# A change to a kernel

A Trainium2 kernel in raw Bass for eight cores. Each change is traced through the code before it is run; then its result is given, and at the end why.

## The inputs

From the reference program:

~~~python
kernel_name = 'mk_metaformer_d2_conv_nchw128_8f74b1'
~~~

The reference program's inputs, by name, type and shape, before any split over the cores:

~~~text
x: float32 [16, 128, 28, 28]
L0_conv_W: float32 [128, 128, 3, 3]
L0_ffn_sigma: float32 [16]
L0_ffn_phi: float32 [4096, 16]
L0_ffn_M_u: float32 [4, 3, 128, 128]
L0_ffn_M_phi_plus: float32 [4, 16, 128, 128]
L0_ffn_M_phi_minus: float32 [4, 16, 128, 128]
L0_ffn_log_weights: float32 [4]
L0_ffn_gumbel: float32 [4]
L1_conv_weights: float32 [128, 128, 3, 3]
L1_conv_bias: float32 [128]
L1_ffn_gate_w: float32 [64, 128]
L1_ffn_gate_b: float32 [64]
L1_ffn_weight1: float32 [64, 129, 512]
L1_ffn_weight2: float32 [64, 513, 128]
~~~

## The kernel

This version passes the check below. Parts that the changes do not touch are left out, as marked.

~~~python
from contextlib import ExitStack
import concourse.bass as bass
from concourse import mybir
F32 = mybir.dt.float32
BF16 = mybir.dt.bfloat16
ALU = mybir.AluOpType
ACT = mybir.ActivationFunctionType
AX_X = mybir.AxisListType.X
CORES = 8
IMAGES = 16
B, C, H, W = IMAGES // CORES, 128, 28, 28
T = H * W
HALF = T // 2
ROWS = H // 2
# ... lines 15 to 18 left out
RG = 32
HOLD_START, HOLD_NORM, HOLD_MAX, HOLD_TURN = 9, 4, 17, 5
STRIPS = 4
STRIP = HALF // STRIPS
GROUPS = 4
PER_GROUP = C // GROUPS
SLOT_SETS = 4
N_OPT, K_F, N_LAG = 4, 16, 3
FRACS = (1, 2, 4, 8)
NF = T // 2
PT, PN = 98, T // 2 // 98
SLOTS = 128 // K_F
MAT_PART = (0, 1, 2, 0, 1, 2, 0, 1)
HAT_PART = (0, 0, 0, 1, 1, 1, 2, 2)
# ... lines 33 to 37 left out
QUAD = 4
CHUNK_QUADS = (13, 12, 12, 12, 13, 12, 12, 12)
# ... lines 40 to 44 left out
YR = 2 * B * 2 * QUAD
E, HID, O = 64, 512, 128
HC = HID // 128
TT, NT = 112, T // 112
EG = E // GROUPS
TE = 4
TSTEPS = EG // TE
# ... lines 52 to 65 left out
class Tile:
    def __init__(self, j, tap, merged):
# ... lines 68 to 70 left out
        self.cols = slice(int(self.dx == 0), W - int(self.dx == 2))
# ... lines 72 to 82 left out
PIECE_STEPS = STEPS // PIECES
# ... lines 84 to 107 left out
def act_runs():
    on = {(t.j, t.tap, g) for tiles in DISTANCE_STEPS[:PIECE_STEPS] for g, t in enumerate(tiles) if t.on_act}
    runs = []
    for j, tap, g in sorted(on):
        if (j, tap, g - 1) not in on:
# ... lines 113 to 115 left out
            runs.append((j, tap, slice(g, stop)))
    return runs
class Mem:
    def __init__(self, nc, ctx, tag):
        self.nc, self.ctx, self.tag = nc, ctx, tag
    def sb(self, name, shape, dt=F32, side="left"):
        return self.ctx.enter_context(self.nc.sbuf_tensor(f"{self.tag}_{name}", shape, dt, side=side))
# ... lines 123 to 128 left out
    def sems(self, names):
        return [self.sem(s) for s in names.split()]
def cols(h):
    return slice(h * HALF, (h + 1) * HALF)
def strip(i):
    return slice(i * STRIP, (i + 1) * STRIP)
def grid(ap):
    return ap.rearrange("p (h w) -> p h w", w=W)
def frame_inner(xpad):
    def inner(q):
        b, h = divmod(q, 2)
        return xpad[:, b, 1 + ROWS * h:1 + ROWS * (h + 1), 1:W + 1]
    return inner
def quarter(x, first=0):
    def at(q):
        b, h = divmod(q, 2)
        return x[:, b, first + h * HALF:first + (h + 1) * HALF]
    return at
def hold_clock(pe, const, bank, n):
    for _ in range(n):
        pe.matmul(bank[:, 0:C], const["mean"][:], const["mean"][:], start=True, stop=True)
class Norm:
    def __init__(self, nc, ctx, tag, const, eps, stat, source, inner, room=None):
        m = Mem(nc, ctx, tag)
        self.const, self.eps, self.stat, self.source, self.inner = const, eps, stat, source, inner
# ... lines 154 to 158 left out
        self.mean_ok, self.centred, self.squared, self.var_ok, self.sd_ok, self.rs_ok, self.spread, self.normed = m.sems(
            "mean_ok centred squared var_ok sd_ok rs_ok spread normed")
    def pe_means(self, pe, image_in=None):
        for q in range(QUARTERS):
            if image_in and q % 2 == 0:
                pe.wait_ge(*image_in[q // 2])
            pe.matmul(self.stat[q][:, 0:HALF], self.const["mean"][:], self.source(q), start=True, stop=True).then_inc(self.mean_ok, 1)
    def pe_variances(self, pe):
        for q in range(QUARTERS):
            pe.wait_ge(self.squared, q + 1)
            for i in range(STRIPS):
                mm = pe.matmul(self.stat[0][RG * q:RG * (q + 1), 0:STRIP], self.const["gather"][:, RG - 1 - i:2 * RG - 1 - i],
                               self.sq[:, q, strip(i)], start=(i == 0), stop=(i == STRIPS - 1))
        mm.then_inc(self.var_ok, 1)
        hold_clock(pe, self.const, self.stat[QUARTERS - 1], HOLD_NORM)
    def pe_spreads(self, pe):
        pe.wait_ge(self.rs_ok, 1)
        for i in range(STRIPS):
            for q in range(QUARTERS):
                rows = slice(RG * q, RG * (q + 1))
                mm = pe.matmul(self.stat[q][:, strip(i)], self.const["spread"][rows, i], self.sd[rows], start=True, stop=True)
                if i == STRIPS - 1:
                    mm.then_inc(self.spread, 1)
# ... lines 182 to 185 left out
    def act_roots(self, act):
        act.wait_ge(self.var_ok, 1)
        act.activation(self.sd, self.stat[0][:, 0:STRIP], ACT.Sqrt, bias=self.const["eps"][:, self.eps:self.eps + 1])\
           .then_inc(self.sd_ok, 1)
    def dve_centre(self, dve):
        for q in range(QUARTERS):
            dve.wait_ge(self.mean_ok, q + 1)
            dve.tensor_tensor(self.inner(q), grid(self.source(q)), grid(self.stat[q][:, 0:HALF]), ALU.subtract).then_inc(self.centred, 1)
    def dve_scale(self, dve):
        for q in range(QUARTERS):
            dve.wait_ge(self.spread, q + 1)
            dve.tensor_tensor(self.inner(q), self.inner(q), grid(self.stat[q][:, 0:HALF]), ALU.mult).then_inc(self.normed, 1)
# ... lines 198 to 200 left out
def layer0_distance(nc, dram, const, gates, x, fp, parts_stored):
    wts, hard, sig = gates["wts"], gates["hard"], gates["sig"]
    with ExitStack() as ctx:
        m = Mem(nc, ctx, "a")
        z = m.sb("z", [128, B, 1 + T + 1])
# ... lines 206 to 209 left out
        signed_sum = m.sb("signed_sum", [128, C])
        edge_sum = m.sb("edge_sum", [RG, C])
        edges = m.sb("edges", [RG, T])
        sides = m.sb("sides", [RG, 4])
        selectors = m.sb("selectors", [128, PER_GROUP * PER_GROUP])
        signed_all = m.sb("signed_all", [128, 1])
        ones = m.sb("ones", [128, C])
        row3 = m.sb("row3", [128, B, T])
        box = m.sb("box", [128, B, T])
        diff = m.sb("diff", [128, SLOT_SETS, GROUPS, B, T])
# ... lines 220 to 225 left out
        phi = m.sb("phi", [PT, 2, PN, RG])
        dft = m.sb("dft", [PT, 2, T])
        norm = Norm(nc, ctx, "an", const, 0, fp, quarter(x), lambda q: grid(quarter(z, 1)(q)))
        strips = dft[:], norm.sq[0:PT].rearrange("p (a h) t -> p a (h t)", a=2)
        acc = m.banks("acc", QUARTERS)
        w_in, ident_in, small_in, cand_in, const_ok, cleared, spread_ok = m.sems(
            "w_in ident_in small_in cand_in const_ok cleared spread_ok")
        x_in = m.sems("x_in0 x_in1")
        step, gate_neg, exp_ok, sig_ok, framed, ones_ok, neg_ok, tables_ok = m.sems(
            "step gate_neg exp_ok sig_ok framed ones_ok neg_ok tables_ok")
        sum_copied, summed, phi_in, signs_ok, constants_ok, constants_taken, act_tile, dve_tile, set_free = m.sems(
            "sum_copied summed phi_in signs_ok constants_ok constants_taken act_tile dve_tile set_free")
        SIGNED, SIGN_SUMS = 1, 2 + GROUPS
        combined, cut = m.sems("combined cut")
        strip_in = m.sems("strip_in0 strip_in1")
        strip_used, edges_ok = m.sems("strip_used edges_ok")
        EDGES_DONE = 9
        block = ctx.enter_context(nc.Block())
        FILTERS = {FILTER_STEP + FILTER_EVERY * i: i for i in range(PN)}
        def image(t):
            return z[:, :, 1:1 + T].rearrange("p b (h w) -> p b h w", w=W)[
# ... lines 247 to 252 left out
        def _(sp):
# ... lines 254 to 257 left out
            sp.dma_start(const["ident"][:], dram["ident"]).then_inc(ident_in, 16)
            sp.dma_start(w[:], dram["w0"]).then_inc(w_in, 16)
            def load_strip(i):
# ... lines 261 to 264 left out
                sp.dma_start(strips[i % 2], dram["dft"][:, :, i]).then_inc(strip_in[i % 2], 16)
            sp.dma_start(phi[:], dram["phi"]).then_inc(phi_in, 16)
            for piece in range(PIECES):
                part = slice(piece * PIECE, (piece + 1) * PIECE)
# ... lines 269 to 271 left out
                if piece == 0:
                    for i in range(PN):
# ... lines 274 to 279 left out
        def _(pool):
            pool.memset(z[:, :, 0:1], 0.0).then_inc(framed, 1)
            pool.memset(z[:, :, T + 1:T + 2], 0.0).then_inc(framed, 1)
# ... lines 283 to 292 left out
        def _(act):
# ... lines 294 to 302 left out
            for n, tiles in enumerate(DISTANCE_STEPS):
                piece, at = divmod(n, PIECE_STEPS)
                if at in CUT_AT:
                    part = CUT_AT[at]
# ... lines 307 to 309 left out
                    act.activation(mpart[:, part], ab[:], ACT.Copy).then_inc(cut, 1)
                if n == SUMS_STEP - 1:
                    act.activation(row3[:], z[:, :, 1:1 + T], ACT.Copy).then_inc(sum_copied, 1)
                if n == SUMS_STEP + 2:
                    act.wait_ge(summed, 2)
                    act.activation(box[:], row3[:], ACT.Copy).then_inc(sum_copied, 1)
# ... lines 316 to 325 left out
        def _(dve):
# ... lines 327 to 331 left out
            dve.memset(const["mean"][:], 1.0 / C).then_inc(const_ok, 1)
            dve.memset(const["eps"][:, 0:1], EPS_C)
            dve.memset(const["eps"][:, 1:2], EPS_T)
            dve.memset(const["gather"][:], 0.0).then_inc(cleared, 1)
            dve.wait_ge(cleared, 1)
            dve.memset(const["gather"][:, RG - 1:RG], 1.0 / C).then_inc(const_ok, 1)
            dve.wait_ge(small_in, 48)
            then(dve.tensor_tensor(soft[:], logw[:], gum[:], ALU.add))
            then(dve.tensor_reduce(col[:, 0:1], soft[:], AX_X, ALU.max))
            dve.tensor_scalar(col[:, 1:2], col[:, 0:1], -1.0, None, ALU.mult).then_inc(gate_neg, 1)
            norm.dve_centre(dve)
            dve.wait_ge(ident_in, 16)
            for q in range(QUARTERS):
                rows = slice(RG * q, RG * (q + 1))
                dve.tensor_copy(const["spread"][rows], const["ident"][rows, RG * q:RG * q + STRIPS, None].to_broadcast([RG, STRIPS, C]))\
                   .then_inc(spread_ok, 1)
            dve.wait_ge(w_in, 16)
            dve.tensor_scalar(neg[:], w[:], -1.0, None, ALU.mult).then_inc(neg_ok, 1)
            norm.dve_invert(dve)
            dve.wait_ge(exp_ok, 1)
            then(dve.tensor_reduce(col[:, 2:3], soft[:], AX_X, ALU.add))
            then(dve.reciprocal(col[:, 3:4], col[:, 2:3]))
            then(dve.tensor_scalar(soft[:], soft[:], col[:, 3:4], None, ALU.mult))
            norm.dve_scale(dve)
            def gate_step(i):
# ... lines 357 to 360 left out
                elif i <= N_OPT:
                    then(dve.tensor_tensor(hard[:, i - 1:i], same[:, i - 1:i], col[:, 5:6], ALU.mult))
                    then(dve.tensor_tensor(col[:, 5:6], col[:, 5:6], hard[:, i - 1:i], ALU.subtract))
                else:
                    then(dve.tensor_tensor(wts[:], hard[:], soft[:], ALU.subtract))
                    then(dve.tensor_tensor(wts[:], wts[:], soft[:], ALU.add))
            def sum_step(i):
                if i < 2:
                    dve.wait_ge(sum_copied, 1)
                    dst = row3[:].rearrange("p b (h w) -> p b h w", w=W)
                    src = z[:, :, 1:1 + T].rearrange("p b (h w) -> p b h w", w=W)
                    to, of = (slice(1, W), slice(0, W - 1)) if i == 0 else (slice(0, W - 1), slice(1, W))
                    to, of = dst[:, :, :, to], src[:, :, :, of]
                else:
                    dve.wait_ge(sum_copied, 2)
                    to, of = (slice(W, T), slice(0, T - W)) if i == 2 else (slice(0, T - W), slice(W, T))
                    to, of = box[:, :, to], row3[:, :, of]
                if i % 2:
                    dve.wait_ge(summed, i)
                dve.tensor_tensor(to, to, of, ALU.add).then_inc(summed, 1)
            def edges_step(i):
                table = edges[:].rearrange("r (h w) -> r h w", w=W)
                taps = const["ident"][0:RG, 0:TAPS].rearrange("r (y x) -> r y x", x=3)
                if i == 0:
                    dve.memset(edges[:], 0.0).then_inc(edges_ok, 1)
                    for k, its in enumerate((taps[:, 0, :], taps[:, 2, :], taps[:, :, 0], taps[:, :, 2])):
                        dve.tensor_reduce(sides[:, k:k + 1], its, AX_X, ALU.add).then_inc(edges_ok, 1)
# ... lines 388 to 395 left out
            def signs_step(g):
                if g == 0:
                    dve.wait_ge(tables_ok, 4)
                    dve.tensor_tensor(signed[:], signed[:], w[:], ALU.mult).then_inc(signs_ok, 1)
                    dve.wait_ge(signs_ok, SIGNED)
                    dve.tensor_scalar(over[:], signed[:], 0.0, None, ALU.max).then_inc(signs_ok, 1)
                dve.tensor_reduce(signed_sum[:, g * PER_GROUP:(g + 1) * PER_GROUP], signed[:, :, :, g], AX_X, ALU.add).then_inc(signs_ok, 1)
            def matrix_step(piece, i):
# ... lines 404 to 408 left out
                if i == 0:
                    v = dve.tensor_scalar(total[:], cand[:, 0], wts[:, 0:1], None, ALU.mult)
                elif i < N_OPT:
                    v = dve.scalar_tensor_tensor(total[:].rearrange("p a c -> p (a c)"), cand[:, i].rearrange("p a c -> p (a c)"),
                                                 wts[:, i:i + 1], total[:].rearrange("p a c -> p (a c)"), ALU.mult, ALU.add)
                elif i == N_OPT:
                    if piece:
                        dve.wait_ge(cut, 3 * piece)
                    dve.tensor_tensor(ab[:, 0], total[:, 0], total[:, 1], ALU.add)
                    v = dve.tensor_tensor(ab[:, 1], total[:, 0], total[:, 1], ALU.subtract)
                else:
                    part = i - N_OPT - 1
                    dve.wait_ge(cut, 3 * piece + part + 1)
                    v = dve.tensor_tensor(ab[:], ab[:], mpart[:, part], ALU.subtract)
# ... lines 423 to 425 left out
            for n, tiles in enumerate(DISTANCE_STEPS):
# ... lines 427 to 432 left out
                for _, g in mine:
# ... lines 434 to 437 left out
                    else:
                        dve.tensor_scalar(tile(n, g), z[:, :, t.dx:t.dx + T], scalar, None, ALU.max).then_inc(dve_tile, 1)
                    done += 1
                    made[g] = done
                for alone, g in mine:
                    if not alone:
# ... lines 444 to 446 left out
                        under = tile(n, g)[:, :, W:T]
                        dve.scalar_tensor_tensor(under, z[:, :, dx:dx + T - W], w[:, t.j, t.merged, g:g + 1], under, ALU.max, ALU.add)\
# ... lines 449 to 458 left out
                if n == EDGES_STEP + 2:
                    dve.wait_ge(constants_ok, 1)
                    dve.tensor_copy(signed_all[:], fp[1][:, 0:1]).then_inc(constants_taken, 1)
                    dve.wait_ge(constants_ok, 2)
                    dve.tensor_copy(edge_sum[:].rearrange("p (g j) -> p j g", g=GROUPS),
                                    fp[2][0:RG, 0:C].rearrange("p (j g) -> p j g", g=GROUPS)).then_inc(constants_taken, 1)
                piece, at = divmod(n, PIECE_STEPS)
                if at in MATRIX_AT:
                    matrix_step(piece, MATRIX_AT[at])
            dve.wait_ge(set_free, STEPS)
            for q in range(1, QUARTERS, 2):
                dve.tensor_scalar(quarter(x)(q), acc[q][:, 0:HALF], signed_all[:, 0:1], None, ALU.add)
        @block.tensor
        def _(pe):
            pe.wait_ge(const_ok, 2)
            hold_clock(pe, const, norm.stat[QUARTERS - 1], HOLD_START)
            norm.pe_means(pe, [(x_in[b], 16) for b in range(B)])
            norm.pe_variances(pe)
            pe.wait_ge(spread_ok, QUARTERS)
            norm.pe_spreads(pe)
            pe.wait_ge(tables_ok, 2)
            acts, dves = 0, 0
            for n, tiles in enumerate(DISTANCE_STEPS):
                if n == EDGES_STEP:
                    pe.wait_ge(ones_ok, 1)
                    pe.wait_ge(signs_ok, SIGN_SUMS)
                    pe.matmul(fp[1][:, 0:1], signed_sum[:], ones[:, 0:1], start=True, stop=True, skip_group_check=True).then_inc(constants_ok, 1)
                    outer = [tap for tap in range(TAPS) if tap != TAPS // 2]
                    for tap in outer:
                        mm = pe.matmul(fp[2][0:RG, 0:C], selectors[:, tap * PER_GROUP:(tap + 1) * PER_GROUP], over[:, :, tap, :],
                                       start=(tap == outer[0]), stop=(tap == outer[-1]), skip_group_check=True)
                    mm.then_inc(constants_ok, 1)
                if n >= EDGES_STEP + 8 and n % 8 == EDGES_STEP % 8 and (n - EDGES_STEP) // 8 - 1 < QUARTERS:
                    q = (n - EDGES_STEP) // 8 - 1
                    b, h = divmod(q, 2)
                    pe.wait_ge(summed, 4)
                    pe.matmul(acc[q][:, 0:HALF], const["ident"][:], quarter(x)(q), start=False, stop=False, skip_group_check=True)
                    pe.matmul(acc[q][:, 0:HALF], ones[:], box[:, b, cols(h)], start=False, stop=False, skip_group_check=True)
                    pe.wait_ge(edges_ok, EDGES_DONE)
                    pe.wait_ge(constants_taken, 2)
                    pe.matmul(acc[q][:, 0:HALF], edge_sum[:], edges[:, cols(h)], start=False, stop=False, skip_group_check=True)
                if n in FILTERS:
                    i = FILTERS[n]
                    pe.wait_ge(phi_in, 16)
                    pe.wait_ge(strip_in[i % 2], 16 * (i // 2 + 1))
                    for g in range(GROUPS):
                        odd, h = divmod(g, 2)
                        mm = pe.matmul(fp[0][RG * g:RG * (g + 1), 0:NF], phi[:, odd, i], strips[i % 2][:, odd, h * NF:(h + 1) * NF],
                                       start=(i == 0), stop=(i == PN - 1), skip_group_check=True)
                    mm.then_inc(strip_used, 1)
                acts += sum(t.on_act for t in tiles)
                dves += sum(not t.on_act for t in tiles) + sum(t.merged is not None for t in tiles)
                pe.wait_ge(act_tile, acts)
                pe.wait_ge(dve_tile, dves)
                for q in range(QUARTERS):
                    b, h = divmod(q, 2)
                    for g, t in enumerate(tiles):
                        r0, r1 = t.rows_of_half(h)
                        at = tile(n, g)[:, b, cols(h)].rearrange("p (h w) -> p h w", w=W)[:, r0:r1, t.cols]
                        to = acc[q][RG * g:RG * (g + 1), 0:HALF].rearrange("p (h w) -> p h w", w=W)[:, r0:r1, t.cols]
                        mm = pe.matmul(to, selectors[:, t.j * PER_GROUP:(t.j + 1) * PER_GROUP], at,
                                       start=(n == 0), stop=(n == STEPS - 1), skip_group_check=True)
                mm.then_inc(set_free, 1)
def chunk_table(tab, n):
    first = sum(CHUNK_QUADS[:n])
    return tab[:, first:first + CHUNK_QUADS[n]]
def spectral_forward(nc, dram, const, gates, sp_, mat, mat_in, tab, tab_out, x, fp, parts_stored):
    PAD = N_LAG - 1
# ... lines 527 to 535 stand in the diff
        hat = m.sb("hat", [128, NF])
        hpart = m.sb("hpart", [128, 3, NF], BF16)
        reach = m.sb("reach", [128, N_OPT])
        turned = m.banks("turned", 2 * B)
        arp = turned
        norm = Norm(nc, ctx, "bn", const, 1, turned, quarter(x), lambda q: grid(quarter(us, PAD)(q)))
# ... lines 542 to 575 stand in the diff
            norm.pe_variances(pe)
            norm.pe_spreads(pe)
# ... lines 578 to 612 stand in the diff
            for part in range(1, 3):
                act.wait_ge(hats_left, part)
                act.activation(hpart[:, part], hat[:], ACT.Copy).then_inc(hats_cut, 1)
# ... lines 616 to 635 stand in the diff
            def then(ins):
                count[0] += 1
                ins.then_inc(step, 1)
                dve.wait_ge(step, count[0])
            dve.tensor_scalar(hat[:], fp[0][:, 0:NF], sig[:, 0:1], None, ALU.mult).then_inc(hat_taken, 1)
            norm.dve_centre(dve)
            for part in range(2):
                dve.wait_ge(hats_cut, part + 1)
                dve.tensor_tensor(hat[:], hat[:], hpart[:, part], ALU.subtract).then_inc(hats_left, 1)
            norm.dve_invert(dve)
            then(dve.memset(sp_["mask"][:], 1.0))
            for i in range(N_OPT):
                v = dve.tensor_reduce(reach[:, i:i + 1], hard[:, 0:i + 1], AX_X, ALU.add)
                if i < N_OPT - 1:
                    v.then_inc(step, 1)
                    count[0] += 1
            then(v)
            norm.dve_scale(dve)
            lo = 0
            for i in reversed(range(N_OPT)):
                hi = T // FRACS[i]
                dve.tensor_scalar(sp_["mask"][:, lo:hi], sp_["mask"][:, lo:hi], reach[:, i:i + 1], None, ALU.mult).then_inc(step, 1)
                count[0] += 1
                lo = hi
            dve.wait_ge(mu_in, 16)
            flat = muw[:].rearrange("p s e -> p (s e)")
            then(dve.tensor_scalar(flat, mu[:, 0].rearrange("p s e -> p (s e)"), wts[:, 0:1], None, ALU.mult))
            for i in range(1, N_OPT):
                v = dve.scalar_tensor_tensor(flat, mu[:, i].rearrange("p s e -> p (s e)"), wts[:, i:i + 1], flat, ALU.mult, ALU.add)
                if i < N_OPT - 1:
                    then(v)
# ... lines 667 to 675 stand in the diff
                dve.tensor_tensor(ar[:, q], arp[q][:, 0:HALF], sp_["mask"][:, cols(h)], ALU.mult).then_inc(ar_masked, 1)
                dve.wait_ge(ar_masked, q + 1)
                dve.tensor_tensor(quarter(x)(q), quarter(x)(q), ar[:, q], ALU.add)
def banks_of(n):
    nq = CHUNK_QUADS[n]
    return [(y, min(GROUPS, nq - GROUPS * y)) for y in range(-(-nq // GROUPS))]
def store_rows(eng, dram, yc, n, y, quads, y_out):
    for f in range(QUAD):
        if quads == 1:
            own = yc[RG * f + f:RG * (f + 1):QUAD, y, 0:C]
        else:
            own = yc[f:RG * quads:QUAD, y, f * C:(f + 1) * C]
        eng.dma_start(dram["yt"][n, y, f, 0:YR // QUAD * quads], own).then_inc(y_out, 16)
def load_rows(eng, dram, ys, n, y_in):
    nq = CHUNK_QUADS[n]
    full = nq // GROUPS
    rows = dram["yt"][n].rearrange("y f (g w r) e -> r (y f g) w e", g=GROUPS, r=2)
    for r in range(2):
        first = r * QUAD * nq
        eng.dma_start(ys[first:first + GROUPS * QUAD * full, n], rows[r, 0:GROUPS * QUAD * full]).then_inc(y_in, 16)
        if nq % GROUPS:
            first += GROUPS * QUAD * full
            eng.dma_start(ys[first:first + QUAD, n], rows[r, GROUPS * QUAD * full::GROUPS]).then_inc(y_in, 16)
def spectral_apply(nc, dram, sp_, mat, mat_in, tab, tab_out, gf1, ys, yc_last, idft, rows_in, late_out, idft_in):
    EQ = 4
    NQ = C // EQ
    GB = 4
    SETS = 2 * CHUNKS
    with ExitStack() as ctx:
        m = Mem(nc, ctx, "bm")
        gf = [m.sb("gf0", [128, 2 * FMAX, C])[:], gf1]
        uc = m.sb("uc", [128, 2, FMAX // QUAD, UC])
        yc = m.sb("yc", [128, YB, 512])
        gp = m.psum("gp", GB)
        yp = m.psum("yp", YB)
        g_made, g_act, g_dve, y_made, y_act, y_dve, applied = m.sems("g_made g_act g_dve y_made y_act y_dve applied")
        uc_in = m.sems("uc_in0 uc_in1")
        uc_copied = m.sem("uc_copied")
        y_out = [m.sem(f"y_out{y}") for y in range(YB)]
        block = ctx.enter_context(nc.Block())
        SPLIT = (1, 3)
        def pieces(n):
            out = []
            for y, quads in banks_of(n):
                for ri in range(2):
                    if quads < GROUPS:
                        out.append((y, quads, ri, slice(0, C), NQ))
                        continue
                    parts = 2 if 2 * y + ri in SPLIT else 1
                    for h in range(parts):
                        out.append((y, quads, ri, slice(h * 512 // parts, (h + 1) * 512 // parts), GB * (len(out) + 1)))
            return out
        def by_column(odd, nf):
            return gf[odd].rearrange("p f e -> p (f e)")[:, 0:2 * nf * C].rearrange("p (e f) -> p e f", f=2 * nf)
        def uses(n, y):
            return sum(1 for i in range(n) if GROUPS * y < CHUNK_QUADS[i])
        def copies(n, y):
            return sum(uses(n, b) for b in range(y % 2, YB, 2)) + y // 2 + 1
        def gather_rows(eng, group):
            for n in ROW_GROUPS[group]:
                for y, _ in banks_of(n):
                    eng.wait_ge(y_out[y], 16 * QUAD * (uses(n, y) + 1))
                load_rows(eng, dram, ys, n, rows_in[group])
        @block.sync
        def _(sp):
            def load_table(n):
# ... lines 742 to 755 left out
            for half, chunks in enumerate((slice(0, CHUNKS // 2), slice(CHUNKS // 2, CHUNKS))):
                sp.dma_start(idft[:, chunks], dram["idft"][:, chunks]).then_inc(idft_in[half], 16)
# ... lines 758 to 764 left out
        def _(pe):
            def make(s, q):
                n, odd = divmod(s, 2)
                nf, f0 = QUAD * CHUNK_QUADS[n], chunk_start(n)
                if s < 2 and q == 0:
                    pe.wait_ge(mat_in[odd], 16 * SLOTS)
# ... lines 771 to 773 left out
                for e in range(EQ):
                    mm = pe.matmul(gp[:, q % GB, e * 2 * nf:(e + 1) * 2 * nf], mat[:, odd, q * EQ + e],
                                   sp_["hats"][:, odd].rearrange("p (r f) -> p r f", r=2)[:, :, f0:f0 + nf],
                                   start=True, stop=True)
                mm.then_inc(g_made, 1)
            def apply(s, y, quads, ri, columns):
                n, odd = divmod(s, 2)
                nf = QUAD * CHUNK_QUADS[n]
                table = uc[:, n % 2].rearrange("c q (t s) -> c q t s", t=2)
                matrices = by_column(odd, nf)
                first, last = columns.start == 0, quads == 1 or columns.stop == 512
                if y == 0 and ri == 0 and first:
# ... lines 786 to 789 left out
                    elif odd == 0:
                        pe.wait_ge(uc_in[n % 2], 16 * (n // 2))
                if odd == 0 and ri == 0 and first and uses(n, y):
                    before = max(i for i in range(n) if GROUPS * y < CHUNK_QUADS[i])
                    pe.wait_ge(y_dve if y % 2 else y_act, copies(before, y))
                for g in range(GROUPS):
                    quad = GROUPS * y + (0 if quads == 1 else g)
                    f = ri * nf + QUAD * quad
                    own = slice(f + g, f + g + 1) if quads == 1 else slice(f, f + QUAD)
                    wide = own.stop - own.start
                    mm = pe.matmul(yp[RG * g:RG * (g + 1), y, columns], table[:, quad, ri, YR // 2 * odd:YR // 2 * odd + YR],
                                   matrices[:, columns.start // wide:columns.stop // wide, own],
                                   start=(odd == 0 and ri == 0), stop=(odd == 1 and ri == 1 and last))
                if ri == 1 and last:
                    if (y, quads) == banks_of(n)[-1]:
                        mm.then_inc(applied, 1)
                    elif odd:
                        mm.then_inc(y_made, 1)
# ... lines 808 to 816 left out
        def take(eng, copy, mine, g_taken, y_taken):
            def matrices(s, q):
                n, odd = divmod(s, 2)
                nf = QUAD * CHUNK_QUADS[n]
                if q == mine:
                    if s == 1:
                        eng.wait_ge(tab_out, 16 * (CHUNKS - 2))
                        eng.wait_ge(uc_copied, 2)
                    if s >= 2:
                        eng.wait_ge(applied, s - 1)
                eng.wait_ge(g_made, s * NQ + q + 1)
                out = by_column(odd, nf)[:, q * EQ:(q + 1) * EQ]
                copy(out, gp[:, q % GB, 0:EQ * 2 * nf].rearrange("p (e f) -> p e f", e=EQ)).then_inc(g_taken, 1)
            def results(n, y, quads):
                last = n == CHUNKS - 1
                if last:
                    eng.wait_ge(g_made, (SETS - 1) * NQ)
                elif uses(n, y):
                    eng.wait_ge(y_out[y], 16 * QUAD * uses(n, y))
                banks = banks_of(n)
                if (y, quads) == banks[-1]:
                    eng.wait_ge(applied, 2 * n + 2)
                else:
                    eng.wait_ge(y_made, sum(len(banks_of(i)) - 1 for i in range(n)) + y + 1)
                wide = 1 if quads == 1 else QUAD
                to, of = (t[:, y, 0:wide * C] for t in (yc_last if last else yc, yp))
                copy(to.rearrange("p (f e) -> p f e", f=wide), of.rearrange("p (e f) -> p f e", f=wide)).then_inc(y_taken, 1)
            for q in range(mine, NQ, 2):
                matrices(0, q)
            for s in range(SETS):
                n, odd = divmod(s, 2)
                mine_left = [(y, quads) for y, quads in banks_of(n) if odd and y % 2 == mine]
# ... lines 849 to 856 left out
        def _(act):
            take(act, lambda o, i: act.activation(o, i, ACT.Copy), 0, g_act, y_act)
# ... lines 859 to 861 left out
def load_experts(eng, dram, w1, w1_in, loads, first=0):
    for i in loads:
        to, of = ((i - n) * W1_STEP for n in (first, 0))
        eng.dma_start(w1[:, to:to + W1_STEP], dram["w1"][:, of:of + W1_STEP]).then_inc(w1_in[i], 16)
def inverse_and_conv(nc, dram, const, mask, x, ys, yc_last, idft, part, rows_in, late_out, idft_in, room, gate, gate_in,
                     w1a, w1b, w1_in, w2a, w2_in):
    with ExitStack() as ctx:
        m = Mem(nc, ctx, "cc")
        xpad = m.sb("xpad", [128, B, HP, WP])
        w = m.sb("w", [128, TAPS, C])
        bias = m.sb("bias", [128, 1])
        inv = m.banks("inv", 2 * B)
        norm = Norm(nc, ctx, "cn", const, 0, m.banks("stat", QUARTERS), quarter(x), frame_inner(xpad), room)
        acc = inv
        inv_ok, masked, last_out, restored, conv_ok, w_in, framed = m.sems("inv_ok masked last_out restored conv_ok w_in framed")
# ... lines 877 to 881 left out
        def _(sp):
            sp.wait_ge(late_out, 16 * QUAD * len(banks_of(last - 1)))
# ... lines 884 to 886 left out
            sp.wait_ge(last_out, 16 * QUAD * len(banks_of(last)))
# ... lines 888 to 903 left out
        def _(pe):
            def back(k, p, n):
                used = 2 * QUAD * CHUNK_QUADS[n]
                return pe.matmul(inv[2 * k + p][:, 0:HALF], ys[0:used, n, B * p + k], idft[0:used, n, p],
                                 start=(n == 0), stop=(n == last))
            for group, chunks in enumerate(ROW_GROUPS):
                pe.wait_ge(rows_in[group], 16 * sum(loads(n) for n in chunks))
                for n in chunks:
                    pe.wait_ge(idft_in[n // (CHUNKS // 2)], 16)
                    for k in range(B):
                        for p in range(2):
                            mm = back(k, p, n)
                            if n == last:
                                mm.then_inc(inv_ok, 1)
# ... lines 918 to 922 left out
            for q in range(QUARTERS):
                b, h = divmod(q, 2)
                pe.wait_ge(norm.normed, 2 * b + 2)
                for tap in range(TAPS):
                    dy, dx = divmod(tap, 3)
                    r0 = h * ROWS + dy
                    mm = pe.matmul(acc[q][:, 0:HALF], w[:, tap], xpad[:, b, r0:r0 + ROWS, dx:dx + W],
                                   start=(tap == 0), stop=(tap == TAPS - 1))
                mm.then_inc(conv_ok, 1)
# ... lines 932 to 936 left out
        def _(dve):
            for k in range(B):
                for p in range(2):
                    dve.wait_ge(inv_ok, 2 * k + p + 1)
                    dve.tensor_tensor(part[:, 2 * k + p], inv[2 * k + p][:, 0:HALF], mask[:, p:T:2], ALU.mult).then_inc(masked, 1)
                for p in range(2):
                    dve.wait_ge(masked, 2 * k + p + 1)
                    dve.tensor_tensor(x[:, k, p:T:2], x[:, k, p:T:2], part[:, 2 * k + p], ALU.add).then_inc(restored, 1)
# ... lines 945 to 948 left out
            for q in range(QUARTERS):
                dve.wait_ge(conv_ok, q + 1)
                dve.scalar_tensor_tensor(quarter(x)(q), acc[q][:, 0:HALF], bias[:, 0:1], quarter(x)(q), ALU.add, ALU.add)
def layer1_route(nc, dram, const, x, probs, px, room, gate, gate_in, w2b, w2_in):
    with ExitStack() as ctx:
        m = Mem(nc, ctx, "cr")
        z = m.sb("z", [128, B, T])
        zt = m.sb("zt", [TT, B, NT, C])
# ... lines 957 to 959 left out
        turned = m.psum("turned", 4)
# ... lines 961 to 963 left out
        norm = Norm(nc, ctx, "ctn", const, 1, [turned[:, q] for q in range(QUARTERS)], quarter(x), lambda q: grid(quarter(z)(q)), room)
        lg, rest = (norm.sq.rearrange("p q t -> p (q t)")[:, i * T:(i + 1) * T] for i in range(2))
        pt = z[0:TT].rearrange("p b t -> p (b t)")[:, 0:NT * B * E].rearrange("p (i e) -> p i e", i=NT)
        logits_ok, biased, neg_ok, exp_ok, step, kept = m.sems("logits_ok biased neg_ok exp_ok step kept")
        turn_ok, turn_taken, summed, px_zero = m.sems("turn_ok turn_taken summed px_zero")
# ... lines 969 to 977 left out
        def _(pool):
            pool.wait_ge(kept, 1)
            pool.memset(px[:], 0.0).then_inc(px_zero, 1)
        @block.tensor
        def _(pe):
# ... lines 983 to 987 left out
            for h in range(2):
                for k in range(B):
                    mm = pe.matmul(lgp[h][E * k:E * (k + 1), 0:HALF], gw, z[:, k, cols(h)], start=True, stop=True)
                mm.then_inc(logits_ok, 1)
            def turn(banks, source):
                for i in range(NT):
                    mm = pe.transpose(turned[0:TT, banks + i // 4, (i % 4) * C:(i % 4 + 1) * C], source[:, i * TT:(i + 1) * TT],
                                      const["ident"][:])
                mm.then_inc(turn_ok, 1)
            for k in range(B):
                turn(2 * k, z[:, k])
            hold_clock(pe, const, sum_p, HOLD_MAX)
            pe.wait_ge(kept, 1)
            pe.wait_ge(turn_taken, 1)
            turn(0, pr[:])
            hold_clock(pe, const, sum_p, HOLD_TURN)
            pe.wait_ge(turn_taken, 3)
            for k in range(B):
                for i in range(NT):
                    mm = pe.matmul(sum_p[:, E * k:E * (k + 1)], zt[:, k, i], pt[:, i, E * k:E * (k + 1)],
                                   start=(i == 0), stop=(i == NT - 1))
            mm.then_inc(summed, 1)
        @block.scalar
        def _(act):
# ... lines 1012 to 1018 left out
            def take(dst, banks, n):
                act.wait_ge(turn_ok, n)
                act.activation(dst[:, 0:4].rearrange("p i c -> p (i c)"), turned[0:TT, banks], ACT.Copy)
                act.activation(dst[:, 4:NT].rearrange("p i c -> p (i c)"), turned[0:TT, banks + 1, 0:(NT - 4) * C], ACT.Copy)\
                   .then_inc(turn_taken, 1)
# ... lines 1024 to 1029 left out
        def _(dve):
# ... lines 1031 to 1040 left out
            dve.tensor_scalar(col[:, 1:2], col[:, 0:1], -1.0, None, ALU.mult).then_inc(neg_ok, 1)
            dve.wait_ge(exp_ok, 1)
            then(dve.reciprocal(col[:, 3:4], col[:, 2:3]))
            then(dve.tensor_scalar(pr[:], pr[:], col[:, 3:4], None, ALU.mult))
# ... lines 1045 to 1048 left out
            dve.tensor_tensor(pr[:], pr[:], rest, ALU.subtract).then_inc(kept, 1)
            dve.wait_ge(summed, 1)
            dve.wait_ge(px_zero, 1)
            for k in range(B):
                dve.tensor_copy(px[:].rearrange("p g e c -> p g (e c)")[:, :, k:k + (EG - 1) * (RG + B) + 1:RG + B],
                                sum_p[:, E * k:E * (k + 1)].rearrange("p (g e) -> p g e", g=GROUPS))
def layer1_experts(nc, dram, const, px, w1a, w1b, w1_in, w2a, w2b, w2_in, probs, x):
    SHIFT = TE * (TSTEPS - 1)
# ... lines 1057 to 1059 left out
    with ExitStack() as ctx:
# ... lines 1061 to 1064 left out
        ht = m.sb("ht", [128, 2, HC, 128 + RG])
# ... lines 1066 to 1071 left out
        b1_in, b2_in, biased, gelu_ok, turn_ok, ht_ok, ht_pad, out_ok, eo_ok, picked, et_ok, sum_ok, added, out = m.sems(
            "b1_in b2_in biased gelu_ok turn_ok ht_ok ht_pad out_ok eo_ok picked et_ok sum_ok added out")
        w1_used, pick_zero, pick_ok = m.sems("w1_used pick_zero pick_ok")
# ... lines 1075 to 1085 left out
        def store(eng, first):
            for q in range(first, QUARTERS, 2):
                eng.wait_ge(added, q + 1)
                eng.dma_start(quarter(dram["out"])(q), quarter(x)(q)).then_inc(out, 16)
# ... lines 1090 to 1104 left out
        def _(pool):
            pool.memset(ht[:, :, :, 128:128 + RG], 0.0).then_inc(ht_pad, 1)
            pool.memset(pick[:], 0.0).then_inc(pick_zero, 1)
            pool.wait_ge(pick_zero, 1)
            for e in range(TE):
                pool.tensor_copy(pick[:, e, SHIFT:].rearrange("p (k g i) -> p k g i", k=B, g=GROUPS)[:, :, :, e],
                                 const["ident"][:].rearrange("p (g i k) -> p k g i", g=GROUPS, k=B)[:, :, :, e]).then_inc(pick_ok, 1)
        @block.tensor
        def _(pe):
            def turn(half):
                pe.wait_ge(gelu_ok, half + 1)
                if half:
                    pe.wait_ge(ht_ok, half)
                for c in range(HC):
                    mm = pe.transpose(tp[:, c * 128:(c + 1) * 128], hid[:, c:HID:HC], const["ident"][:])
                mm.then_inc(turn_ok, 1)
            def own_rows(t):
# ... lines 1122 to 1124 left out
                for e in range(TE):
                    first = SHIFT - TE * t
                    mm = pe.matmul(et_p[:, 0:O], pick[:, e, first:first + B * E], eo[:, t, e * O:(e + 1) * O],
                                   start=(t == 0 and e == 0), stop=(t == TSTEPS - 1 and e == TE - 1))
                if t == TSTEPS - 1:
                    mm.then_inc(picked, 1)
            for e in range(EG):
# ... lines 1132 to 1135 left out
                w1, at = (w1a, e) if e < W1_PARTS[0] else (w1b, e - W1_PARTS[0])
                half, i = divmod(e, EG // 2)
                for g in range(GROUPS):
                    mm = pe.matmul(hp[half][RG * g:RG * (g + 1), :], px[:, g, e], w1[:, at, g], start=(i == 0), stop=(i == EG // 2 - 1))
                if e % W1_STEP == W1_STEP - 1:
                    mm.then_inc(w1_used, 1)
            pe.wait_ge(ht_pad, 1)
            for t in range(TSTEPS):
                half = t // (TSTEPS // 2)
                if t == 1:
                    turn(1)
                pe.wait_ge(ht_ok, half + 1)
                for c in range(HC):
                    weights, there, count = w2(W2_LOADS * t + c // HALF_C, c % HALF_C)
                    pe.wait_ge(there, count)
                    for g in range(GROUPS):
                        first = RG * g + B * TE * t
                        mm = pe.matmul(op[t][RG * g:RG * (g + 1), :], ht[:, half, c, first:first + RG], weights[:, g],
                                       start=(c == 0), stop=(c == HC - 1))
                mm.then_inc(out_ok, 1)
# ... lines 1156 to 1164 left out
        def _(act):
            for half in range(2):
                act.wait_ge(biased, half + 1)
                act.activation(hid[:], hid[:], ACT.Gelu).then_inc(gelu_ok, 1)
                act.wait_ge(turn_ok, half + 1)
                act.activation(ht[:, half, :, 0:128], tp[:].rearrange("p (c k) -> p c k", c=HC), ACT.Copy).then_inc(ht_ok, 1)
            store(act, 1)
        @block.vector
        def _(dve):
            dve.wait_ge(b1_in, 16)
            for half in range(2):
                dve.wait_ge(w1_used, (half + 1) * EG // 2 // W1_STEP)
                if half:
                    dve.wait_ge(turn_ok, half)
                dve.tensor_tensor(hid[:], hp[half][:], b1[:], ALU.add).then_inc(biased, 1)
# ... lines 1180 to 1184 left out
            dve.tensor_tensor(et[:], et_p[:, 0:O], b2[:], ALU.add).then_inc(et_ok, 1)
            for q in range(QUARTERS):
                dve.wait_ge(sum_ok, q + 1)
                dve.tensor_tensor(quarter(x)(q), acc[q][:, 0:HALF], quarter(x)(q), ALU.add).then_inc(added, 1)
def build(nc, dram):
    with ExitStack() as ctx:
        m = Mem(nc, ctx, "k")
        spread = m.sb("spread", [128, QUARTERS * STRIPS, C])[:]
        const = {"ident": m.sb("ident", [128, 128]), "mean": m.sb("mean", [128, 128]), "eps": m.sb("eps", [128, 2]),
                 "gather": m.sb("gather", [128, 2 * RG - 1]), "spread": spread[:, 0:STRIPS]}
        x = m.sb("x", [128, B, T])
        parts_stored, late_out = m.sems("parts_stored late_out")
        rows_in = [m.sem(f"rows_in{i}") for i in range(len(ROW_GROUPS))]
        idft_in = m.sems("idft_in0 idft_in1")
        mat_in = m.sems("mat_in0 mat_in1")
# ... lines 1200 to 1208 left out
        even, odd = (mat[:, s].rearrange("p e d -> p (e d)").bitcast(F32) for s in range(2))
# ... lines 1210 to 1215 left out
        with ExitStack() as hats_ctx:
            mh = Mem(nc, hats_ctx, "h")
            sp_ = {"mask": mask, "hats": mh.sb("hats", [128, 2, T], BF16)}
# ... lines 1219 to 1238 left out
def _transform_tables(np):
# ... lines 1240 to 1243 left out
    fwd = np.stack([re, im], axis=1)
    fwd = fwd.reshape(PN, PT, 2, T).transpose(1, 2, 0, 3)
# ... lines 1246 to 1255 left out
def _layouts(np, x, L0_conv_W, L0_ffn_sigma, L0_ffn_phi, L0_ffn_M_u, L0_ffn_M_phi_plus, L0_ffn_M_phi_minus,
             L0_ffn_log_weights, L0_ffn_gumbel, L1_conv_weights, L1_conv_bias, L1_ffn_gate_w, L1_ffn_gate_b,
             L1_ffn_weight1, L1_ffn_weight2):
    dft, idft = _transform_tables(np)
# ... lines 1260 to 1293 left out
    dram = {k: nc.dram_tensor(f"in_{k}", a.shape, F32, kind="ExternalInput").ap() for k, a in shared.items()}
# ... lines 1295 to 1303 left out
~~~

## The check

Each version is built for the chip and then run in the instruction-level simulator with its race detector on. The run must end, and the outputs must be finite and agree with the reference within bounds. A version can fail by a data race, a semaphore race, a deadlock, NaN or inf, wrong values, a read of memory that it has not written, or a refusal by the build. The simulator fills memory that was never written with NaN and refuses most reads of bytes that still belong to an earlier tile.

## Change 1, to the kernel above

~~~diff
--- before.py
+++ after.py
@@ -527,9 +527,10 @@
     wts, hard, sig = gates["wts"], gates["hard"], gates["sig"]
     with ExitStack() as ctx:
         m = Mem(nc, ctx, "bf")
-        dft = m.sb("dft", [PT, 2, PN, T])
+        dft = m.sb("dft", [PT, 2, 2, PN // 2, 2, NF // 2])
         us = m.sb("us", [128, B, PAD + T])
-        ut = m.sb("ut", [PT, B, 2, PN, C])
+        kept = m.sb("kept", [128, B, 2, NF])
+        ut = m.sb("ut", [PT, B, 2, 2, PN // 2, C])
         ar = m.sb("ar", [128, QUARTERS, HALF])
         mu = m.sb("mu", [128, N_OPT, N_LAG, C])
         muw = m.sb("muw", [128, N_LAG, C])
@@ -542,34 +543,45 @@
         fwd = [turned, fp]
         dft_in, mu_in, hat_taken, hats_cut, hats_left, hats_stored, hats_in, step, muw_ok = m.sems(
             "dft_in mu_in hat_taken hats_cut hats_left hats_stored hats_in step muw_ok")
-        turn_ok, turn_taken, ar_ok, ar_masked, fwd_ok, re_ok, im_ok, padded = m.sems(
-            "turn_ok turn_taken ar_ok ar_masked fwd_ok re_ok im_ok padded")
+        turn_ok, turn_taken, ar_ok, ar_masked, fwd_ok, kept_ok, sums_ok, table_ok, padded = m.sems(
+            "turn_ok turn_taken ar_ok ar_masked fwd_ok kept_ok sums_ok table_ok padded")
         block = ctx.enter_context(nc.Block())
         def columns(k, p, ri, by_i):
             at = tab[:].rearrange("c q (t s b r f) -> c q f t s b r", t=2, s=3, b=B, r=2)[:, :, :, by_i]
             return at[:, :, :, 0:3:2, k, ri] if p == 0 else at[:, :, :, 1:2, k, ri]
-        def bank(k, p, ri):
-            src = fwd[k][2 * p + ri][:, 0:NF].rearrange("c (q f) -> c q f", f=QUAD)
-            return src[:, :, :, None].to_broadcast([128, NF // QUAD, QUAD, 2 if p == 0 else 1])
+        LOW, HIGH = slice(0, NF // QUAD // 2), slice(NF // QUAD // 2, NF // QUAD)
+        def half(k, p, s, ri, flipped):
+            src = (fwd[k][2 * p + 1] if s else kept[:, k, p])[:, ri * NF // 2:(ri + 1) * NF // 2]
+            src = (src[:, ::-1] if flipped else src).rearrange("c (q f) -> c q f", f=QUAD)
+            return src[:, :, :, None].to_broadcast([128, NF // QUAD // 2, QUAD, 2 if p == 0 else 1])
+        def rows_of(i):
+            return slice(PT // 2 * (i % 2), PT // 2 * (i % 2 + 1))
+        def load_transform(eng, p):
+            for i in range(PN):
+                for s in range(2):
+                    eng.dma_start(dft[rows_of(i), p, s, i // 2], dram["dft"][s::2, p, i].rearrange("j (r f) -> j r f", r=2)[:, :, 0:NF // 2])\
+                       .then_inc(dft_in, 16)
         def load_matrices(eng, odd, s):
             eng.dma_start(mat[s:128:SLOTS, odd].rearrange("k (q e) d -> k q (e d)", q=SLOTS),
                           dram["mat_parts"][:, :, MAT_PART[s], odd].rearrange("q k c -> k q c")).then_inc(mat_in[odd], 16)
         @block.sync
         def _(sp):
+            load_transform(sp, 0)
             sp.dma_start(mu[:], dram["mu"]).then_inc(mu_in, 16)
-            sp.dma_start(dft[:], dram["dft"]).then_inc(dft_in, 16)
-            for s in range(SLOTS // 2):
-                load_matrices(sp, 0, s)
-            for s in range(SLOTS // 2):
-                load_matrices(sp, 1, s)
-                load_matrices(sp, 1, s + SLOTS // 2)
-            sp.wait_ge(re_ok, 2 * B)
-            sp.wait_ge(im_ok, 2 * B)
+            for odd in range(2):
+                for s in range(SLOTS // 2 + 2 * odd):
+                    load_matrices(sp, odd, s)
+            sp.wait_ge(table_ok, 2 * B)
             for n in range(2, CHUNKS):
                 sp.dma_start(dram["utab"][n, :, 0:CHUNK_QUADS[n]], chunk_table(tab, n)).then_inc(tab_out, 16)
         @block.gpsimd
         def _(pool):
             pool.memset(us[:, :, 0:PAD], 0.0).then_inc(padded, 1)
+            pool.wait_ge(hats_stored, 16)
+            parts = dram["hat_parts"].rearrange("(g r) h f -> h r g f", r=RG)
+            for s in range(SLOTS):
+                pool.dma_start(sp_["hats"][s:128:SLOTS].rearrange("k a (h f) -> k (a h) f", h=2), parts[HAT_PART[s], 0:K_F]).then_inc(hats_in, 16)
+            pool.wait_ge(hats_in, 16 * SLOTS)
         @block.tensor
         def _(pe):
             norm.pe_means(pe)
@@ -578,35 +590,35 @@
             pe.wait_ge(padded, 1)
             for k in range(B):
                 pe.wait_ge(norm.normed, QUARTERS)
-                for odd in range(2):
-                    for i in range(PN):
-                        first = PAD + odd + 2 * PT * i
-                        mm = pe.transpose(turned[2 * k + odd][0:PT, i * C:(i + 1) * C], us[:, k, first:first + 2 * PT - 1:2],
-                                          const["ident"][:])
+                for p in range(2):
+                    for s in range(2):
+                        for c in range(PN // 2):
+                            first = PAD + 4 * PT * c + 2 * s + p
+                            at = (2 * s + c) * C
+                            mm = pe.transpose(turned[2 * k + p][0:PT, at:at + C], us[:, k, first:first + 4 * PT - 3:4], const["ident"][:])
                     mm.then_inc(turn_ok, 1)
             pe.wait_ge(turn_taken, 2 * B)
-            pe.wait_ge(dft_in, 16)
+            pe.wait_ge(dft_in, 16 * 4 * PN)
             for k in range(B):
                 if k == 1:
                     pe.wait_ge(hat_taken, 1)
                 for p in range(2):
-                    for ri in range(2):
-                        for i in range(PN):
-                            mm = pe.matmul(fwd[k][2 * p + ri][:, 0:NF], ut[:, k, p, i], dft[:, p, i, ri * NF:(ri + 1) * NF],
-                                           start=(i == 0), stop=(i == PN - 1))
-                        mm.then_inc(fwd_ok, 1)
+                    for s in range(2):
+                        for c in range(PN // 2):
+                            mm = pe.matmul(fwd[k][2 * p + s][:, 0:NF], ut[:, k, p, s, c], dft[:, p, s, c].rearrange("t r f -> t (r f)"),
+                                           start=(c == 0), stop=(c == PN // 2 - 1))
+                    mm.then_inc(fwd_ok, 1)
             pe.wait_ge(muw_ok, 1)
             for q in range(QUARTERS):
                 k, h = divmod(q, 2)
-                pe.wait_ge(im_ok if q % 2 else re_ok, q // 2 + 1)
+                pe.wait_ge(sums_ok, q // 2 + 1)
                 for s in range(N_LAG):
                     mm = pe.matmul(arp[q][:, 0:HALF], muw[:, s, :], us[:, k, PAD - s + h * HALF:PAD - s + (h + 1) * HALF],
                                    start=(s == 0), stop=(s == N_LAG - 1))
                 mm.then_inc(ar_ok, 1)
         @block.scalar
         def _(act):
-            for s in range(SLOTS // 2, SLOTS):
-                load_matrices(act, 0, s)
+            load_transform(act, 1)
             act.wait_ge(hat_taken, 1)
             act.activation(hpart[:, 0], hat[:], ACT.Copy).then_inc(hats_cut, 1)
             norm.act_squares(act)
@@ -616,20 +628,22 @@
             norm.act_roots(act)
             act.wait_ge(hats_cut, 3)
             act.dma_start(dram["hat_parts"], hpart[:]).then_inc(hats_stored, 16)
+            for s in range(SLOTS // 2, SLOTS):
+                load_matrices(act, 0, s)
             for n in range(2 * B):
-                k, odd = divmod(n, 2)
+                k, p = divmod(n, 2)
                 act.wait_ge(turn_ok, n + 1)
-                act.activation(ut[:, k, odd].rearrange("p i c -> p (i c)"), turned[n][0:PT, :], ACT.Copy).then_inc(turn_taken, 1)
-            act.wait_ge(hats_stored, 16)
-            parts = dram["hat_parts"].rearrange("(g r) h f -> h r g f", r=RG)
-            for s in range(SLOTS):
-                act.dma_start(sp_["hats"][s:128:SLOTS].rearrange("k a (h f) -> k (a h) f", h=2), parts[HAT_PART[s], 0:K_F]).then_inc(hats_in, 16)
+                act.activation(ut[:, k, p].rearrange("t s i c -> t (s i c)"), turned[n][0:PT, :], ACT.Copy).then_inc(turn_taken, 1)
+            for s in range(SLOTS - 2, SLOTS):
+                load_matrices(act, 1, s)
             for k in range(B):
                 for p in range(2):
-                    act.wait_ge(fwd_ok, 4 * k + 2 * p + 1)
-                    act.activation(columns(k, p, 0, 0), bank(k, p, 0), ACT.Copy)
-                    act.activation(columns(k, p, 1, 1), bank(k, p, 0), ACT.Copy).then_inc(re_ok, 1)
-            act.wait_ge(hats_in, 16 * SLOTS)
+                    act.wait_ge(fwd_ok, 2 * k + p + 1)
+                    act.activation(kept[:, k, p], fwd[k][2 * p][:, 0:NF], ACT.Copy).then_inc(kept_ok, 1)
+                for p in range(2):
+                    act.wait_ge(sums_ok, 2 * k + p + 1)
+                    act.activation(columns(k, p, 1, 1), columns(k, p, 0, 0), ACT.Copy)
+                    act.activation(columns(k, p, 1, 0), columns(k, p, 0, 1), ACT.Copy, scale=-1.0).then_inc(table_ok, 1)
         @block.vector
         def _(dve):
             count = [0]
@@ -667,9 +681,16 @@
             v.then_inc(muw_ok, 1)
             for k in range(B):
                 for p in range(2):
-                    dve.wait_ge(fwd_ok, 4 * k + 2 * p + 2)
-                    dve.tensor_copy(columns(k, p, 1, 0), bank(k, p, 1))
-                    dve.tensor_scalar(columns(k, p, 0, 1), bank(k, p, 1), -1.0, None, ALU.mult).then_inc(im_ok, 1)
+                    dve.wait_ge(kept_ok, 2 * k + p + 1)
+                    for ri in range(2):
+                        to = columns(k, p, ri, 0)
+                        dve.tensor_tensor(to[:, LOW], half(k, p, 0, ri, False), half(k, p, 1, ri, False), ALU.add)
+                        if p == 0 and ri == 0:
+                            first, less = half(k, p, 0, 0, True), half(k, p, 1, 0, True)
+                        else:
+                            first, less = (half(k, p, s, 1 if p == 0 else 1 - ri, True) for s in (1, 0))
+                        v = dve.tensor_tensor(to[:, HIGH], first, less, ALU.subtract)
+                    v.then_inc(sums_ok, 1)
             for q in range(QUARTERS):
                 k, h = divmod(q, 2)
                 dve.wait_ge(ar_ok, q + 1)
~~~

### Trace

1. Hunks, in diff order.
   - Buffers: `dft` becomes [98, 2, 2, 2, 2, 196]. `kept` [128, 2, 2, 392] is new. `ut` becomes [98, 2, 2, 2, 2, 128].
   - Semaphores: `re_ok`, `im_ok` go; `kept_ok`, `sums_ok`, `table_ok` come.
   - Helpers: `bank` gives way to `half`, `LOW`, `HIGH`, `rows_of`, `load_transform`.
   - SP queue: loads `dft[:, 0]`, then `mu`, then other shares of `mat`; it gates the table store on `table_ok`.
   - Pool: now issues the eight `hats` loads.
   - PE: transposes with step 4, two-chunk matmuls into `fwd[k][2 * p + s]`, `fwd_ok` once per p, and `sums_ok` before the lag matmuls.
   - ACT: loads `dft[:, 1]`, moves its `mat` loads, copies to `kept`, then fills the rest of `tab`.
   - DVE: forms sums and differences into `tab`.

2. Space. `dft` goes from 2·4·784 = 6272 floats a partition to 3136; `kept` adds 1568; `ut` keeps 2048. The total shrinks, so no sum is needed.

3. Transform load. `dft[rows_of(i), p, s, i // 2]` takes `dram["dft"][s::2, p, i]`. For i = 0 the rows are 0:49, for i = 1 they are 49:98, and i = 3 gives chunk 1, rows 49:98. The source has 49 rows of 784, split (r=2, f=392) and cut to 196, so both sides are [49, 2, 196]. Every cell is written: 8 DMAs for each p, 16 in all. PE waits `16 * 4 * PN` = 256, which is the full count, so DMA completion order does not matter.

4. Transposes. `first = PAD + 4 * PT * c + 2 * s + p`. First trip: 2, step 4, 98 columns. Last: 2+392+2+1 = 397, last column 397+388 = 785, inside `us` of width 786. The bank column is (2s+c)·128, at most 384+128 = 512, one bank. Row l of chunk c holds time 4(98c+l)+2s+p; the loaded table row 49(i%2)+j' of chunk i//2 is time 2(98i+2j'+s)+p, the same time. `mm.then_inc(turn_ok, 1)` stands at the depth of the `for s` line, so it fires once per p: four in all, matching `act.wait_ge(turn_ok, n + 1)`.

5. Matmuls. `ut[:, k, p, s, c]` is 98 by 128, the moving operand 98 by 392, the output 392 fp32 columns in bank 2p+s. `fwd_ok` fires once per p after both s, four in all; ACT waits 2k+p+1, from 1 to 4. The banks of `turned` are free by `turn_taken` 4, those of `fp` by `hat_taken`. TensorE completes matmuls in order, as the Trainium skill states, so the increment on the last one covers both banks.

6. `mat` shares. SP takes odd 0 slots 0–3 and odd 1 slots 0–5; ACT takes odd 0 slots 4–7 and odd 1 slots 6–7. Eight each, so `16 * SLOTS` in `spectral_apply` is met.

7. Is the `hats` load still ordered now that ACT's wait is gone? Pool waits `hats_stored` 16 before reading `dram["hat_parts"]`, and then `hats_in` 128 before leaving its block. That closes it.

8. Could the k loop hang? ACT at k = 0 sets `kept_ok` to 1 and 2, then waits `sums_ok` 1 and 2. DVE waits `kept_ok` 1, writes, sets `sums_ok` 1, and so on; before that DVE needs only `mu_in` and work that does not depend on ACT's table. PE needs `sums_ok` 1 for q = 0 and 1, 2 for q = 2 and 3. No cycle appears.
   Bank reuse: `arp[0]` and `arp[1]` are read by ACT's `kept` copy of p = 0 and by DVE's sum of p = 0, both before `sums_ok` 1. Closed.

9. DVE operands. `half(..., 0, ...)` is SBUF `kept`, `half(..., 1, ...)` is PSUM, so each `tensor_tensor` has one PSUM input, which is allowed. `LOW` and `HIGH` are 49 quads each, 49·4 = 196. Both operands come out [128, 49, 4, 2] for p = 0 and [128, 49, 4, 1] for p = 1. The reflected half with its signs is consistent for p = 0: real A−B, imaginary B−A. For p = 1 it swaps real and imaginary, which fits a half-sample shift under a negative exponent; the lines of `_transform_tables` that fix the sign are left out.

10. What does `tab` hold after DVE? `to = columns(k, p, ri, 0)` with signature `columns(k, p, ri, by_i)`. So for each k and p the regions (ri, by_i) = (0, 0) and (1, 0) are written: real part and imaginary part. The removed code filled four: (0,0) real, (1,1) real, (1,0) imaginary, (0,1) minus imaginary.

11. Who writes (1,1) and (0,1) now? ACT's first line: `act.activation(columns(k, p, 1, 1), columns(k, p, 0, 0), ACT.Copy)`. It reads the real part, written before `sums_ok`, and fills (1,1). Good.
    The second: `act.activation(columns(k, p, 1, 0), columns(k, p, 0, 1), ACT.Copy, scale=-1.0)`. The output comes first in this call. The destination is (1,0), which DVE has just written; the source is (0,1).

12. Could (0,1) have been written earlier? At k = 0, p = 0 the source is t = 1, s slots 0 and 2, b = 0, r = 0. Only `columns(...)` names regions of `tab` in the printed code of this function, and its writers are DVE at by_i = 0, ACT at (1,1), and this line at (1,0). No loop trip reaches (0,1): other k change b, other p change s, never the pair (t=1, r=0). The old writer, DVE's `tensor_scalar(..., -1.0, ...)`, is deleted. The allocation of `tab` is in lines left out, so whether its bytes served layer 0 is not visible; either way, under this name they are unwritten.

13. Consequence. The first trip, once `sums_ok` reaches 1, reads unwritten bytes on every schedule. If that read were let through, the good imaginary part would be overwritten as well, and the stores to `dram["utab"]` and the use in `apply` would carry it on.

14. Weighing. Loads, counts, banks and waits close, and no race or hang is met before this. The certain fault is ACT's swapped destination and source on the negated copy: a read of `tab` cells that nothing fills. The forecast is a refused read of unwritten or stale bytes; the nearest alternative is that the same cells surface only as NaN.

Verdict before the run: it reads memory that it has not written, or goes out of bounds (chance of passing: 3 in 100).

### Result

The version read memory that it had not written, or went out of bounds.

~~~text
RuntimeError: Attempt to read data for sbuf tensor h_gf1 (id: 46) accessed memory that's potentially conflicting with
  - a_diff (line 122, 
~~~

## Trying a fix

Steps 11 to 14 found it: ACT's negated copy reads `columns(k, p, 0, 1)`. The message, cut after `line 122`, names `h_gf1`, likely the tensor beneath `tab`, whose bytes still belong to `a_diff`. The repair exchanges destination and source; no other printed copy has them swapped.

~~~diff
--- before.py
+++ after.py
@@ -644,5 +644,5 @@
                     act.wait_ge(sums_ok, 2 * k + p + 1)
                     act.activation(columns(k, p, 1, 1), columns(k, p, 0, 0), ACT.Copy)
-                    act.activation(columns(k, p, 1, 0), columns(k, p, 0, 1), ACT.Copy, scale=-1.0).then_inc(table_ok, 1)
+                    act.activation(columns(k, p, 0, 1), columns(k, p, 1, 0), ACT.Copy, scale=-1.0).then_inc(table_ok, 1)
         @block.vector
         def _(dve):
~~~

The source is now the imaginary part that DVE writes before `sums_ok`, and the destination is the region left empty, so all four regions are filled before `table_ok` reaches 4. Shapes and counts stay as they were. The remaining risk is a fault hidden behind the refused read: a wrong sign in the reflected halves, or an ordering gap in the moved `hats` and `mat` loads. Reflection about a quarter turn gives exactly the printed signs, so a pass is likely. Chance of passing: 88 in 100.

The patched version passed the check.

The pass confirms that the swapped operands alone stopped the failing version, and that the moved loads and the reflected halves stay within the check's bounds. It proves no hunk alone, and the patched version was not run on a chip. The patch cures the fault and gives up nothing of the change. That `h_gf1` lies beneath `tab` was a guess at left-out lines, and the cause marked it as likely.

## Why change 1 failed

The rule comes from the check: most reads of bytes that still belong to an earlier tile are refused. A region needs its new writer before any read of it.

Before the change, DVE's `dve.tensor_scalar(columns(k, p, 0, 1), bank(k, p, 1), -1.0, ...)` filled (0, 1) straight from PSUM, and no engine read `tab` to fill another part of it.

A chip would be harmed as well (not run): by the code, stale values negated would replace the good imaginary part in the table that `utab` stores.

The trace in hindsight. Steps 10 to 13 decided it: the regions listed, their writers named, and the output-first call read correctly.

One sentence of step 12 is too wide: "Only `columns(...)` names regions of `tab` in the printed code of this function". The SP store names them too, through `chunk_table(tab, n)`. That is a read, so the list of writers stands.

The recounts hold: 16 DMAs give 256, the last transpose column is 785 of 786, and `turn_ok` and `fwd_ok` each reach 4.

Step 12 left open whether layer 0 had used `tab`'s bytes; if `tab` is a view of `gf1`, the message answers that. In any case it settles step 14's choice between a refused read and NaN. Step 9's sign rested on left-out table lines; the pass of the patched version supports it in the simulator.

To carry over. When a change fills part of a table by copying from another part, list every region with its writer and check on each copy which operand is the output. A region whose old writer the change deletes must be a destination before it is a source.
